# A change to a kernel

A Trainium2 kernel in raw Bass. Each change is traced through the code before it is run; then its result is given, and at the end why.

## The inputs

From the reference program:

~~~python
kernel_name = 'mk_cond_resid_d4_seqx_r8_7f607d'
~~~

The reference program's inputs, by name, type and shape:

~~~text
x: float32 [128, 32, 128]
itok_B_0_2: int32 [128]
itok_Sx32_0_1023: int32 [32, 32]
condB_uprev: float32 [128]
itok_B_0_7: int32 [128]
itok_B_0_15: int32 [128]
mask_SxS_bk0: bool [32, 32]
mask_Sx32_bk1: bool [32, 32]
L0_cond_W1: float32 [128, 32]
L0_cond_b1: float32 [32]
L0_cond_v: float32 [32]
L1_cond_Wq: float32 [128, 128]
L1_cond_bq: float32 [128]
L1_cond_Wk: float32 [128, 128]
L1_cond_bk: float32 [128]
L1_cond_Wv: float32 [128, 128]
L1_cond_bv: float32 [128]
L1_cond_Wo: float32 [128, 128]
L1_cond_bo: float32 [128]
L2_cond_wi: float32 [512, 128]
L2_cond_wo: float32 [128, 512]
L2_cond_common_wi_a: float32 [16, 128]
L2_cond_common_wi_b: float32 [512, 16]
L2_cond_common_wo_a: float32 [16, 512]
L2_cond_common_wo_b: float32 [128, 16]
L2_cond_experts_wi_a: float32 [8, 16, 128]
L2_cond_experts_wi_b: float32 [8, 512, 16]
L2_cond_experts_wo_a: float32 [8, 16, 512]
L2_cond_experts_wo_b: float32 [8, 128, 16]
L3_cond_fc1_w: float32 [512, 128]
L3_cond_fc1_b: float32 [512]
L3_cond_fc2_w: float32 [96, 512]
L3_cond_fc2_b: float32 [96]
L3_cond_experts_w: float32 [16, 32, 512]
L3_cond_experts_b: float32 [16, 32]
~~~

## The kernel

This version passes the check below. Parts that the changes do not touch are left out, as marked.

~~~python
from contextlib import ExitStack
import concourse.bass as bass
from concourse import mybir
F32 = mybir.dt.float32
F32R = mybir.dt.float32r
I32 = mybir.dt.int32
U8 = mybir.dt.uint8
ALU = mybir.AluOpType
ACT = mybir.ActivationFunctionType
AX = mybir.AxisListType
P = 128
B = 128
S = 32
D = 128
Q4 = P // S
G = 4
TOK = G * P
NBLK = B * S // TOK
ROWS = G * Q4
TILES = B // Q4
A0 = 32
TH = 3
H = 16
DH = D // H
HG = 4
H4 = H // HG
F = 512
FC = F // P
RANK = 16
E2 = 8
E3 = 16
PART = 32
SHARED = D - PART
SCALE = DH ** -0.5
NEG = -1e30
LAM_MAX, LAM_RATE, ALPHA = 10.0, 5.0, 2.0
# ... lines 37 to 40 left out
R_IA, R_IB, R_OA, R_OB, R_FB, R_END = 0, D, D + F, D + 2 * F, 2 * D + 2 * F, 3 * D + 2 * F
# ... lines 42 to 44 left out
EARLY = W_END + R_END + I_END
DMA_ROWS = [r for r in range(ROWS) if r % Q4 != Q4 - 1]
def cond_resid_kernel(nc, xt, xn, ints, bools, cols, attn_w, rank_w, ffn_w, fc2t, e3t, out):
    with ExitStack() as ctx:
        def sb(name, shape, dt=F32):
            return ctx.enter_context(nc.sbuf_tensor(name, shape, dt))
        def bank(name):
            return ctx.enter_context(nc.psum_tensor(name, [P, 512], F32))
        def sem(name):
            return ctx.enter_context(nc.semaphore(name))
# ... lines 55 to 71 left out
        def parts(name, shape):
            return sb(name + "_h", shape, F32R), sb(name + "_l", shape, F32R)
# ... lines 74 to 132 left out
        pA0, pA1, pS0, pS1, pV, pB0, pB1, pB2 = (
            bank(n) for n in ("pA0", "pA1", "pS0", "pS1", "pV", "pB0", "pB1", "pB2"))
        pS = [pS0, pS1]
        GIN = [pB1, pB2, pS0, pS1]
        WOUT = [[pB1, pA0, pB0, pB2], [pB1, pS0, pB0, pB2]]
# ... lines 138 to 155 left out
        low_ps, low_sb, lowl_sb = sem("low_ps"), sem("low_sb"), sem("lowl_sb")
        hid_ps, hid_sb, rwo_sb = sem("hid_ps"), sem("hid_sb"), [sem("rwo_sb%d" % g) for g in range(G)]
        aT_ps, aT_sb, bpair_sb, weff_ps, weff_sb = (
            sem("aT_ps"), sem("aT_sb"), sem("bpair_sb"), sem("weff_ps"), sem("weff_sb"))
# ... lines 160 to 165 left out
        def at(eng, s, value):
            if isinstance(value, int) and value <= 0:
                return
            eng.wait_ge(s, value)
        N_FFN, N_RW = 2, 1 + FC
        PREP_VEC = [0]
        def bias_steps(first, last):
            n = last - first
            def by_token(x):
                return x[:, :].unsqueeze(1).to_broadcast([P, n, S])
            def by_tile(x):
                return x[:, first:last].unsqueeze(2).to_broadcast([P, n, S])
            b, t = bias[:, first:last, :], btmp[:, first:last, :]
            return ((b, by_token(ltab), by_tile(sparse), ALU.mult),
                    (t, by_token(ntab), by_tile(dense), ALU.mult), (b, b, t, ALU.add))
# ... lines 181 to 183 left out
            def load_xT(i):
                at(sp, x1_sb, i)
                sp.dma_start(xT[:, :], xt[i]).then_inc(ld_xT, 16)
            def load_xN(i):
                at(sp, pool_ps, i)
                sp.dma_start(xN[:, :, :], xn[i]).then_inc(ld_xN, 16)
            def load_x(i):
                load_xT(i)
                load_xN(i)
            def store(i):
                at(sp, res_sb, i + 1)
                sp.dma_start(out[i], o_s[:, :, :]).then_inc(st_out, 16)
# ... lines 196 to 210 left out
            def gather(i):
                for r in DMA_ROWS:
                    if r % Q4 == 0:
                        at(sp, out_ps, G * (i - 1) + r // Q4 + 1)
                    e = sp.value_load(e2i[0:1, bass.ds(ROWS * i + r, 1)], min_val=0, max_val=E2 - 1)
                    sp.dma_start(rwo[:, r, :, :].rearrange("p c d -> p (c d)"),
                                 weff[:, bass.ds(e, 1), :, :].rearrange("p o c d -> p (o c d)")).then_inc(rwo_sb[r // Q4], 16)
# ... lines 218 to 234 left out
        def _(pool):
            ids_made = [0]
            def step(ins):
                ids_made[0] += 1
                ins.then_inc(ids_sb, 1)
                pool.wait_ge(ids_sb, ids_made[0])
            def wrap(col, width, n):
                x, t = intf[:, col:col + width], under[:, 0:width]
                step(pool.tensor_scalar(t, x, 0.0, float(n), ALU.is_lt, ALU.mult))
                step(pool.tensor_tensor(x, x, t, ALU.add))
                step(pool.tensor_scalar(x, x, 0.0, float(n - 1), ALU.max, ALU.min))
            def scorer_blocks():
                pool.memset(vblk[:, :], 0.0).then_inc(vblk_sb, 1)
                pool.wait_ge(vblk_sb, 1)
                pool.wait_ge(ld_scorer, 32)
                for q in range(Q4):
                    k = slice(S * q, S * q + S)
                    pool.tensor_copy(vblk[k, k], scorer_s[k, 1:2].to_broadcast([S, S])).then_inc(vblk_sb, 1)
                pool.wait_ge(vblk_sb, 1 + Q4)
            def indices():
                pool.wait_ge(ld_bools, 16)
                step(pool.tensor_copy(mk[:, :], bools_s[:, :].bitcast(U8)))
                pool.wait_ge(prep, P_INTS)
                wrap(I_IDX, S, S)
                step(pool.tensor_scalar(idxm[:, :], intf[:, I_IDX:I_IDX + S], 1.0, None, ALU.add))
                step(pool.tensor_tensor(idxm[:, :], idxm[:, :], mk[:, S:2 * S], ALU.mult))
                step(pool.tensor_scalar(idxm[:, :], idxm[:, :], -1.0, None, ALU.add))
                assert ids_made[0] == IDS_IDX
            def strength():
                pool.wait_ge(prep_act, 1)
                step(pool.tensor_scalar(lam[:, :], lam[:, :], LAM_MAX, 2.0, ALU.mult, ALU.min))
                step(pool.tensor_scalar(sparse[:, :], lam[:, :], 1.0, None, ALU.is_ge))
                step(pool.tensor_scalar(dense[:, :], lam[:, :], 1.0, None, ALU.is_lt))
                step(pool.tensor_tensor(dense[:, :], dense[:, :], lam[:, :], ALU.mult))
                assert ids_made[0] == IDS_LAM
            def third_layer_ids():
                wrap(I_E3, B, E3)
                step(pool.tensor_scalar(oh3[:, :], intf[0:E3 + 1, I_E3:I_E3 + B], cols_s[0:E3 + 1, C_E3:C_E3 + 1],
                                        None, ALU.is_equal))
                assert ids_made[0] == IDS_OH3
            def second_layer_ids():
                wrap(I_E2, B, E2)
                step(pool.tensor_copy(e2i[:, :], intf[:, I_E2:I_E2 + B]))
            def later_ids():
                step(pool.tensor_scalar(oh2[:, :], intf[:, I_E2:I_E2 + B], cols_s[:, C_E2:C_E2 + 1], ALPHA,
                                        ALU.is_equal, ALU.mult))
                step(pool.tensor_copy(e3i[:, :], intf[:, I_E3:I_E3 + B]))
                assert ids_made[0] == IDS_END
            def values_home():
                pool.memset(vb[:, :, :, :, :], 0.0).then_inc(prep_pool, 1)
                pool.wait_ge(prep_pool, 1)
                for q in range(Q4):
                    pool.memset(vb[S * q:S * q + S, :, :, q, DH:DH + 1], 1.0).then_inc(prep_pool, 1)
                pool.wait_ge(prep_pool, 1 + Q4)
# ... lines 289 to 294 left out
            def subtract_max(i, g):
                at(pool, mx_sb, G * i + g + 1)
                pool.tensor_tensor(sc[:, g % 2, :, :], sc[:, g % 2, :, :],
                                   rmax[:, g % 2, :].unsqueeze(2).to_broadcast([P, H, S]),
                                   ALU.subtract).then_inc(sub_sb, 1)
            def biased_x3(i):
                at(pool, x3l_sb, i + 1)
                at(pool, x3t_ps, i)
                pool.tensor_tensor(x3b[:, :].rearrange("p (r s) -> p r s", s=S),
                                   x3T[:, :].rearrange("p (r s) -> p r s", s=S),
                                   fbias[:, bass.ds(ROWS * i, ROWS)].unsqueeze(2).to_broadcast([P, ROWS, S]),
                                   ALU.add).then_inc(x3b_sb, 1)
            def expert_weights(i, part):
                if isinstance(i, int) and i == NBLK - 1:
                    pool.wait_ge(row_ps, part + 1)
                elif part == 0:
                    at(pool, fin_ps, i + 1)
                for r in range(Q4 * part, Q4 * part + Q4):
                    e = pool.value_load(e3i[0:1, bass.ds(ROWS * i + r, 1)], min_val=0, max_val=E3 - 1)
                    pool.tensor_copy(rw[:, r, :, SHARED:D],
                                     e3t_s[:, bass.ds(e, 1), :, :].rearrange("p o c n -> p (o c) n"))\
                        .then_inc(rw_sb, 1)
            def out_weights(i):
                for g in range(G):
                    at(pool, out_ps, G * (i - 1) + g + 1)
                    row = Q4 * g + Q4 - 1
                    e = pool.value_load(e2i[0:1, bass.ds(ROWS * i + row, 1)], min_val=0, max_val=E2 - 1)
                    pool.tensor_copy(rwo[:, row, :, :].rearrange("p c d -> p (c d)"),
                                     weff[:, bass.ds(e, 1), :, :].rearrange("p o c d -> p (o c d)")).then_inc(rwp_sb, 1)
            def weight_lows(to, first, width, n):
                at(pool, w_high, n)
                pool.tensor_tensor(ffn_p[1][:, to:to + width], ffn_s[:, first:first + width],
                                   ffn_p[0][:, to:to + width], ALU.subtract).then_inc(w_low, 1)
# ... lines 328 to 343 left out
            def step_of(n):
                at(pool, x3b_sb, n - 1)
                if isinstance(n, int) and n == 1:
                    pool.wait_ge(weff_sb, E2)
                    pool.wait_ge(w_low, 3)
                out_weights(n - 1)
                if isinstance(n, int) and n == 1:
                    pool.wait_ge(ld_rw, 16 * N_RW)
                subtract_max(n, 0)
# ... lines 353 to 368 left out
        def _(act):
# ... lines 370 to 374 left out
            def tanh(i):
                at(act, h_ps, i + 1)
                act.activation(th[:, :], pV[:, 0:P], ACT.Tanh, bias=scorer_s[:, 0:1]).then_inc(th_sb, 1)
            def l0_exps(i):
                at(act, l0_step, L0_STEPS * i + 3)
                act.activation(l0e[:, :, :], l0s[:, :, :], ACT.Exp).then_inc(l0_exp, 1)
            def spread_weights(i):
                at(act, l0_step, L0_STEPS * (i + 1))
                at(act, pool_ps, i)
                for q in range(Q4):
                    k = slice(S * q, S * q + S)
                    act.activation(poolP[k, :, k], poolT[k, :, :], ACT.Copy).then_inc(spread_sb, 1)
            def queries(i):
                at(act, q_ps, i + 1)
                at(act, sc_ps, HG * i)
                act.activation(qT[:, :], pA1[:, :], ACT.Identity, bias=bqk[:, 0:1]).then_inc(q_sb, 1)
            def values(i):
                at(act, v_ps, i + 1)
                for q in range(Q4):
                    part = slice(S * q, S * q + S)
                    act.activation(vb[part, :, :, q, 0:DH].rearrange("p g h d -> p (g h) d"),
                                   pV[part, :].rearrange("p (n d) -> p n d", d=DH), ACT.Copy).then_inc(v_sb, 1)
            def exps(i, g):
                t = G * i + g
                at(act, sub_sb, t + 1)
                at(act, pt_sb, t - 1)
                act.activation(ex[:, g % 2, :, :], sc[:, g % 2, :, :], ACT.Exp).then_inc(ex_sb, 1)
            def relu(i, c):
                at(act, hid_ps, FC * i + c + 1)
                act.activation(hid[:, c, :], [pB1, pB2, pB0, pB1][c][:, :], ACT.Relu).then_inc(hid_sb, 1)
            def gelu(i, c):
                at(act, g_ps, FC * i + c + 1)
                act.activation(hT[:, c, :], GIN[c][:, :], ACT.Gelu,
                               bias=cols_s[:, C_FC1B + c:C_FC1B + c + 1]).then_inc(g_sb, 1)
            def out_rows(i):
                at(act, out_ps, G * (i + 1))
                act.activation(outn[:, :, :].rearrange("p g d -> p (g d)"), pB2[:, :], ACT.Copy).then_inc(outn_sb, 1)
            def out_factor():
                act.wait_ge(aT_ps, 1)
                act.activation(aT[:, :], pA1[:, :], ACT.Copy).then_inc(aT_sb, 1)
            def expert_out(half, j):
                act.wait_ge(weff_ps, Q4 * half + j + 1)
                act.activation(weff[:, 2 * j:2 * j + 2, 2 * half:2 * half + 2, :].rearrange("p k c d -> p c k d"),
                               WOUT[half][j][:, :].rearrange("p (c k d) -> p c k d", c=2, k=2),
                               ACT.Copy).then_inc(weff_sb, 1)
            def x2_high(i):
                at(act, x2_sb, i + 1)
                act.activation(x2p[0][:, :], x2T[:, :], ACT.Copy).then_inc(x2h_sb, 1)
            def table(n, function):
                at(act, tables, 2 * n - (2 if function is ACT.Exp else 1))
                act.activation(spare[:, :], cols_s[:, C_IOTA:C_IOTA + 1], function).then_inc(tables, 1)
            def weight_highs(to, first, width):
                act.activation(ffn_p[0][:, to:to + width], ffn_s[:, first:first + width], ACT.Copy).then_inc(w_high, 1)
            def token_major(i, ps=pB0):
                at(act, x3t_ps, i + 1)
                act.activation(x3n[:, :], ps[:, :], ACT.Copy).then_inc(x3n_sb, 1)
            def next_x():
                act.wait_ge(x1_sb, 1)
                act.dma_start(xT[:, :], xt[1]).then_inc(ld_xT, 16)
                act.wait_ge(pool_ps, 1)
                act.dma_start(xN[:, :, :], xn[1]).then_inc(ld_xN, 16)
            for hg in range(HG):
                k = slice(S * hg, S * hg + S)
                act.activation(bqk[k, :], cols_s[k, C_BQ:C_BK + HG].rearrange("p (b a) -> p a b", b=2)[:, hg, :],
                               ACT.Copy).then_inc(bqk_sb, 1)
            act.wait_ge(ld_scorer, 32)
            tanh(0)
            l0_exps(0)
            act.wait_ge(busy_sb, 2)
            spread_weights(0)
            act.wait_ge(prep, P_COUNT)
            act.activation(ltab[:, :], ctab[:, :], ACT.Ln).then_inc(prep_act, 1)
            next_x()
            act.wait_ge(bqk_sb, HG)
            queries(0)
            act.activation(spare[:, :], cols_s[:, C_IOTA:C_IOTA + 1], ACT.Exp).then_inc(prep_act, 1)
            act.wait_ge(prep_act, 3)
            act.wait_ge(prep_pool, 1 + Q4)
            values(0)
            act.wait_ge(ld_ffn, 16 * N_FFN)
            weight_highs(N_EIA, W_EIA, P + F)
            exps(0, 0)
            weight_highs(N_FC1, W_FC1, F)
            exps(0, 1)
            out_factor()
            tanh(1)
            exps(0, 2)
            l0_exps(1)
            expert_out(0, 0)
            expert_out(0, 1)
            exps(0, 3)
            expert_out(0, 2)
            expert_out(0, 3)
            spread_weights(1)
            act.wait_ge(prep, P_PRODUCTS)
            weight_highs(N_I, W_I, F)
            expert_out(1, 0)
            expert_out(1, 1)
            expert_out(1, 2)
            expert_out(1, 3)
            x2_high(0)
            def step_of(n, last, next_block=True):
                queries(n)
                table(n, ACT.Exp)
                if next_block:
                    tanh(n + 1)
                if last is not None:
                    token_major(last)
                if next_block:
                    l0_exps(n + 1)
                exps(n, 0)
                values(n)
                exps(n, 1)
                relu(n - 1, 0)
                relu(n - 1, 1)
                exps(n, 2)
                relu(n - 1, 2)
                relu(n - 1, 3)
                exps(n, 3)
                table(n, ACT.Gelu)
                if next_block:
                    spread_weights(n + 1)
                out_rows(n - 1)
                x2_high(n)
                for c in range(FC):
                    gelu(n - 1, c)
            step_of(1, None)
            with act.Fori(2, NBLK - 1) as n:
                step_of(n, n - 2)
            step_of(NBLK - 1, NBLK - 3, False)
            for c in range(FC):
                relu(NBLK - 1, c)
            out_rows(NBLK - 1)
            token_major(NBLK - 2, pA1)
            for c in range(FC):
                gelu(NBLK - 1, c)
            act.wait_ge(res_sb, NBLK - 1)
            token_major(NBLK - 1)
        @block.tensor
        def _(pe):
            mm = pe.matmul
            def keep_busy(n, ps, w):
                for _ in range(n):
                    mm(ps[:, :], w[:, 0:P], w[:, 0:TOK], start=True, stop=True)
            def scorer_in(i):
                at(pe, ld_xT, 16 * (i + 1))
                at(pe, x2_sb, i - 1)
                rows = xT[:, :].rearrange("p (g q s) -> p g q s", g=G, q=Q4)
                for q in range(Q4):
                    last = mm(pV[S * q:S * q + S, 0:P], w1_s[:, 0:A0], rows[:, :, q, :], start=True, stop=True)
                last.then_inc(h_ps, 1)
            def scorer_out(i):
                at(pe, th_sb, i + 1)
                at(pe, q_sb, i)
                mm(pA1[:, 0:P], vblk[:, :], th[:, :], start=True, stop=True).then_inc(s_ps, 1)
            def pooling(i):
                at(pe, ld_xN, 16 * (i + 1))
                at(pe, spread_sb, Q4 * (i + 1))
                at(pe, k_sb, i)
                for g in range(G):
                    last = mm(pA0[:, P * g:P * g + P], xN[:, g, :], poolP[:, g, :], start=True, stop=True)
                last.then_inc(pool_ps, 1)
            def project(i, ps, w, done):
                at(pe, x1_sb, i + 1)
                mm(ps[:, :], w[:, :], x1T[:, :], start=True, stop=True).then_inc(done, 1)
            def queries(i):
                project(i, pA1, wq_s, q_ps)
            def keys(i):
                project(i, pA0, wk_s, k_ps)
            def values(i):
                at(pe, th_sb, (1 if i == 0 else min(i + 2, NBLK)) if isinstance(i, int) else i + 2)
                for g in range(G):
                    last = mm(pV[:, P * g:P * g + P], x1T[:, P * g:P * g + P], wv_s[:, :], start=True, stop=True)
                last.then_inc(v_ps, 1)
            def by_head(ps):
                return ps[:, :].rearrange("p (h g t) -> p h g t", h=H4, g=G)
            def scores(i, pair):
                if pair == 0:
                    at(pe, q_sb, i + 1)
                    at(pe, k_sb, i + 1)
                    at(pe, g_sb, FC * (i - 1))
                at(pe, sc_sb, HG * i + 2 * pair)
                pe.sem_inc(sc_begun, 1)
                last = [None, None]
                for g in range(G):
                    for q in range(Q4):
                        row = slice(P * g + S * q, P * g + S * q + S)
                        for u in range(2):
                            k = slice(S * (2 * pair + u), S * (2 * pair + u) + S)
                            last[u] = mm(by_head(pS[u])[S * q:S * q + S, :, g, :], qT[k, row], kb[k, :, row],
                                         start=True, stop=True)
                last[0].then_inc(sc_ps, 1)
                last[1].then_inc(sc_ps, 1)
            def weigh(i, hg):
                at(pe, pt_sb, HG * i + hg + 1)
                if hg == 0:
                    at(pe, v_sb, Q4 * (i + 1))
                if hg == 2:
                    at(pe, on_sb, HG * i + 2)
                w = Q4 * (DH + 1)
                for g in range(G):
                    for h4 in range(H4):
                        at_col = (hg % 2) * G * w + g * w
                        last = mm(pV[S * h4:S * h4 + S, at_col:at_col + w], pt[:, hg % 2, G * h4 + g, :],
                                  vb[:, g, H4 * hg + h4, :, :], start=True, stop=True)
                last.then_inc(pv_ps, 1)
            def attn_out(i):
                at(pe, o_sb, i + 1)
                mm(pV[:, :], wo_s[:, :], oT[:, :, :], start=True, stop=True).then_inc(wo_ps, 1)
            def parts3(ps, w, x, start, stop, low=None):
                mm(ps, w[0], x[0], start=start, stop=False)
                mm(ps, w[1], x[0], start=False, stop=False)
                if low is not None:
                    at(pe, *low)
                return mm(ps, w[0], x[1], start=False, stop=stop)
            def weight(first, c=0):
                return [w[:, first + P * c:first + P * c + P] for w in ffn_p]
            def chunk(pair, c):
                return [w[:, c, :] for w in pair]
            def whole(pair):
                return [w[:, :] for w in pair]
            HID = [pB1, pB2, pB0, pB1]
            def low(i):
                at(pe, x2h_sb, i + 1)
                at(pe, x3_sb, 2 * i - 1)
                parts3(pB0[:, :], weight(N_EIA), whole(x2p), True, True, (x2l_sb, i + 1)).then_inc(low_ps, 1)
            def hidden(i, c):
                if c == 1:
                    at(pe, res_sb, i - 1 if isinstance(i, int) and i == NBLK - 1 else i)
                if c == 2:
                    at(pe, x3n_sb, i - 1 if isinstance(i, int) and i == NBLK - 1 else i)
                if c == 3:
                    at(pe, hid_sb, FC * i + 1)
                parts3(HID[c][:, :], weight(N_I, c), whole(x2p), True, False)
            def hidden_expert(i, c):
                at(pe, low_sb, 2 * (i + 1))
                parts3(HID[c][:, :], weight(N_EIB, c), whole(lowp), False, True, (lowl_sb, i + 1)).then_inc(hid_ps, 1)
            def out_rows(i):
                at(pe, hid_sb, FC * (i + 1))
                for g in range(G):
                    at(pe, rwo_sb[g], 16 * len(DMA_ROWS) // G * (i + 1))
                    at(pe, rwp_sb, G * i + g + 1)
                    for c in range(FC):
                        for q in range(Q4):
                            tok = slice(P * g + S * q, P * g + S * q + S)
                            last = mm(pB2[S * q:S * q + S, P * g:P * g + P], hid[:, c, tok],
                                      rwo[:, Q4 * g + q, c, :], start=(c == 0), stop=(c == FC - 1))
                    last.then_inc(out_ps, 1)
            def out_turn(i):
                at(pe, outn_sb, i + 1)
                for g in range(G):
                    last = pe.transpose(pB0[:, P * g:P * g + P], outn[:, g, :], ident[:, :])
                last.then_inc(outT_ps, 1)
            def out_factor():
                pe.wait_ge(ld_ffn, 16 * N_FFN)
                pe.wait_ge(q_sb, 1)
                for c in range(FC):
                    last = pe.transpose(pA1[:, P * c:P * c + P], ffn_s[:, W_EOA + P * c:W_EOA + P * c + P],
                                        ident[:, :])
                last.then_inc(aT_ps, 1)
            def base_out(half, j):
                if half == 0 and j == 0:
                    pe.wait_ge(prep, P_WO)
                if half == 0 and j == 1:
                    pe.wait_ge(k_sb, 1)
                if half == 0 and j == 2:
                    pe.wait_ge(prep, P_PRODUCTS)
                if half == 0 and j == 3:
                    pe.wait_ge(prep, P_FBIAS)
                if half == 1 and j == 1:
                    pe.wait_ge(sc_sb, 3)
                elif half == 1:
                    pe.wait_ge(weff_sb, j + 1)
                first = 2 * half
                base = ffn_s[:, W_O + P * first:W_O + P * first + 2 * P]
                mm(WOUT[half][j][:, :], ident[:, :],
                   base.rearrange("p (c d) -> p c d", c=2).unsqueeze(2).to_broadcast([P, 2, 2, D]),
                   start=True, stop=False)
            def pairs_out(half):
                if half == 0:
                    pe.wait_ge(aT_sb, 1)
                    pe.wait_ge(bpair_sb, 3)
                for c in range(2):
                    for j in range(Q4):
                        k = slice(S * j, S * j + S)
                        first = P * (2 * half + c)
                        last = mm(WOUT[half][j][:, 2 * P * c:2 * P * c + 2 * P], aT[k, first:first + P],
                                  bpair[k, :, :], start=False, stop=(c == 1))
                        if c == 1:
                            last.then_inc(weff_ps, 1)
            def fc1(i):
                at(pe, x3_sb, 2 * (i + 1))
                for c in range(FC - 1):
                    if c == 2:
                        at(pe, sc_sb, G * NBLK if isinstance(i, int) and i == NBLK - 1 else G * (i + 2))
                    high, low_part = weight(N_FC1, c)
                    mm(GIN[c][:, :], high, x3p[0][:, :], start=True, stop=False)
                    mm(GIN[c][:, :], low_part, x3p[0][:, :], start=False, stop=False)
                at(pe, x3l_sb, i + 1)
                for c in range(FC - 1):
                    mm(GIN[c][:, :], weight(N_FC1, c)[0], x3p[1][:, :], start=False, stop=True).then_inc(g_ps, 1)
                parts3(GIN[FC - 1][:, :], weight(N_FC1, FC - 1), whole(x3p), True, True).then_inc(g_ps, 1)
            def token_major(i, ps=pB0):
                at(pe, x3b_sb, i + 1)
                if not (isinstance(i, int) and i >= NBLK - 2):
                    at(pe, low_sb, 2 * (i + 2) - 1)
                for g in range(G):
                    last = pe.transpose(ps[:, P * g:P * g + P], x3b[:, P * g:P * g + P], ident[:, :])
                last.then_inc(x3t_ps, 1)
            def final(i, g, ps=pB2):
                if g == 0:
                    at(pe, rw_sb, ROWS * (i + 1))
                    at(pe, g_sb, FC * (i + 1))
                for c in range(FC):
                    for q in range(Q4):
                        tok = slice(P * g + S * q, P * g + S * q + S)
                        last = mm(ps[S * q:S * q + S, P * g:P * g + P], hT[:, c, tok],
                                  rw[:, Q4 * g + q, c, :], start=(c == 0), stop=(c == FC - 1))
                if ps is not pB2:
                    last.then_inc(row_ps, 1)
                elif g == G - 1:
                    last.then_inc(fin_ps, 1)
            LAST = [pV, pA1, pA0, pB1]
            def final_by_chunk(i):
                at(pe, rw_sb, ROWS * (i + 1))
                at(pe, x3n_sb, i)
                at(pe, res_sb, i)
                for c in range(FC):
                    at(pe, g_sb, FC * i + c + 1)
                    for g in range(G):
                        for q in range(Q4):
                            tok = slice(P * g + S * q, P * g + S * q + S)
                            last = mm(LAST[g][S * q:S * q + S, 0:P], hT[:, c, tok],
                                      rw[:, Q4 * g + q, c, :], start=(c == 0), stop=(c == FC - 1))
                        if c == FC - 1:
                            last.then_inc(end_ps, 1)
            def factor(first, width):
                return rank_s[0:RANK, first:first + width]
            def prepare_wi():
                mm(pB0[:, :], factor(R_IA, D), factor(R_IB, F), start=True, stop=True).then_inc(prep_pe, 1)
            def prepare_wo():
                for c in range(FC):
                    last = mm(pB1[:, P * c:P * c + P], factor(R_OA + P * c, P), factor(R_OB, D), start=True, stop=True)
                last.then_inc(prep_pe, 1)
                mm(pB2[:, 0:1], wo_s[:, :], cols_s[:, C_BV:C_BV + 1], start=True, stop=True).then_inc(prep_pe, 1)
            def prepare_last_bias():
                pe.wait_ge(ids_sb, IDS_OH3)
                mm(pB2[:, P:P + B], rank_s[:, R_FB:R_END], oh3[:, :], start=True, stop=True).then_inc(prep_pe, 1)
            pe.wait_ge(busy_sb, 1)
            keep_busy(9, pS0, x2p[0])
            pe.wait_ge(ld_w1, 16)
            pe.sem_inc(fin_ps, 1)
            scorer_in(0)
            keep_busy(2, pS0, x2p[0])
            pe.wait_ge(vblk_sb, 1 + Q4)
            scorer_out(0)
            keep_busy(14, pS0, x2p[0])
            pooling(0)
            keep_busy(2, pS0, x2p[0])
            pe.wait_ge(ld_attn, 16)
            keys(0)
            queries(0)
            values(0)
            pe.wait_ge(ld_rank, 16)
            pe.wait_ge(ld_cols, 16)
            prepare_wo()
            keep_busy(3, pS0, x2p[0])
            scores(0, 0)
            keep_busy(3, pA0, x2p[0])
            prepare_wi()
            prepare_last_bias()
            keep_busy(4, pA0, x2p[0])
            scores(0, 1)
            keep_busy(3, pA0, x2p[0])
            base_out(0, 0)
            out_factor()
            pe.wait_ge(v_sb, Q4)
            scorer_in(1)
            base_out(0, 1)
            pe.wait_ge(th_sb, 2)
            weigh(0, 0)
            pe.wait_ge(aT_sb, 1)
            scorer_out(1)
            base_out(0, 2)
            base_out(0, 3)
            pairs_out(0)
            weigh(0, 1)
            base_out(1, 0)
            base_out(1, 1)
            weigh(0, 2)
            weigh(0, 3)
            base_out(1, 2)
            base_out(1, 3)
            pairs_out(1)
            pe.wait_ge(w_high, 2)
            attn_out(0)
            pe.wait_ge(weff_sb, 5)
            pooling(1)
            pe.wait_ge(weff_sb, 6)
            keep_busy(4, pS0, ffn_p[0])
            def step_of(n, last, next_block=True):
                if last is None:
                    pe.wait_ge(weff_sb, 2 * Q4)
                    pe.wait_ge(w_low, 1)
                low(n - 1)
                queries(n)
                keys(n)
                if last is not None:
                    token_major(last)
                if next_block:
                    scorer_in(n + 1)
                if last is not None:
                    final(last, 0)
                    final(last, 1)
                else:
                    pe.wait_ge(w_low, 3)
                    hidden(n - 1, 0)
                    hidden_expert(n - 1, 0)
                if next_block:
                    scorer_out(n + 1)
                if last is not None:
                    final(last, 2)
                scores(n, 0)
                if last is not None:
                    final(last, 3)
                values(n)
                if last is not None:
                    hidden(n - 1, 0)
                    hidden_expert(n - 1, 0)
                scores(n, 1)
                hidden(n - 1, 1)
                hidden_expert(n - 1, 1)
                weigh(n, 0)
                hidden(n - 1, 2)
                hidden_expert(n - 1, 2)
                weigh(n, 1)
                hidden(n - 1, 3)
                hidden_expert(n - 1, 3)
                weigh(n, 2)
                out_rows(n - 1)
                weigh(n, 3)
                if next_block:
                    pooling(n + 1)
                out_turn(n - 1)
                attn_out(n)
                fc1(n - 1)
            step_of(1, None)
            with pe.Fori(2, NBLK - 1) as n:
                step_of(n, n - 2)
            step_of(NBLK - 1, NBLK - 3, False)
            low(NBLK - 1)
            final(NBLK - 2, 0, pA0)
            final(NBLK - 2, 1, pA0)
            for c in range(FC):
                hidden(NBLK - 1, c)
                hidden_expert(NBLK - 1, c)
            final(NBLK - 2, 2, pA0)
            out_rows(NBLK - 1)
            final(NBLK - 2, 3, pA0)
            out_turn(NBLK - 1)
            token_major(NBLK - 2, pA1)
            keep_busy(2, pS0, ffn_p[0])
            fc1(NBLK - 1)
            token_major(NBLK - 1, pB0)
            final_by_chunk(NBLK - 1)
        @block.vector
        def _(dve):
            tt, ts, stt = dve.tensor_tensor, dve.tensor_scalar, dve.scalar_tensor_tensor
            def step(ins):
                PREP_VEC[0] += 1
                ins.then_inc(prep, 1)
                dve.wait_ge(prep, PREP_VEC[0])
            def prepare_pooling():
                dve.wait_ge(ld_ints, 16)
                step(dve.tensor_copy(intf[:, :], ints_s[:, :]))
                assert PREP_VEC[0] == P_INTS
                step(ts(cnt[:, :], intf[:, I_TYPE:I_TYPE + TILES], 0.0, None, ALU.is_equal))
                step(stt(neg_c[:, :], intf[:, I_TYPE:I_TYPE + TILES], 1.0, cnt[:, :], ALU.is_equal, ALU.subtract))
                dve.wait_ge(ld_cols, 16)
                mask_tokens(0, TILES)
                count_tokens(0, G)
            def mask_tokens(first, last):
                n = last - first
                step(tt(masked[:, first:last, :], cols_s[:, C_SIGN:C_SIGN + S].unsqueeze(1).to_broadcast([P, n, S]),
                        neg_c[:, first:last].unsqueeze(2).to_broadcast([P, n, S]), ALU.is_equal))
            def count_tokens(first, last):
                c = cnt[:, first:last]
                step(dve.tensor_reduce(c, masked[:, first:last, :], AX.X, ALU.add))
                step(ts(c, c, -1.0, float(S), ALU.mult, ALU.add))
            def prepare_hits():
                dve.wait_ge(ids_sb, IDS_IDX)
                step(tt(hits[:, :, :], idxm[:, :].unsqueeze(1).to_broadcast([P, S, S]),
                        cols_s[:, C_IOTA:C_IOTA + S].unsqueeze(2).to_broadcast([P, S, S]), ALU.is_equal))
            def prepare_counts():
                step(dve.tensor_reduce(ntab[:, :], hits[:, :, :], AX.X, ALU.add))
                step(ts(ctab[:, :], ntab[:, :], 1.0, None, ALU.max))
                assert PREP_VEC[0] == P_COUNT
                step(ts(ztab[:, :], ntab[:, :], -0.5, -2 * NEG, ALU.add, ALU.mult))
                step(ts(ntab[:, :], mk[:, 0:S], -1.0, None, ALU.add))
            def prepare_bias():
                dve.wait_ge(prep_act, 2)
                dve.wait_ge(ids_sb, IDS_LAM)
                step(tt(ltab[:, :], ltab[:, :], ztab[:, :], ALU.min))
                for args in bias_steps(0, G):
                    step(tt(*args))
            def later_bias(first, last):
                for args in bias_steps(first, last):
                    step(tt(*args))
            def prepare_product(first, ps, n):
                dve.wait_ge(prep_pe, n)
                dve.wait_ge(ld_ffn, 16 * N_FFN)
                w = ffn_s[:, first:first + F]
                step(stt(w, ps[:, :], ALPHA, w, ALU.mult, ALU.add))
            def prepare_biases():
                dve.wait_ge(prep_pe, 4)
                step(tt(bo_eff[:, :], pB2[:, 0:1], cols_s[:, C_BO:C_BO + 1], ALU.add))
                step(dve.tensor_copy(fbias[:, :], pB2[:, P:P + B]))
                assert PREP_VEC[0] == P_FBIAS
            def pool_weights(i, part):
                n = L0_STEPS * i
                if part == 0:
                    at(dve, s_ps, i + 1)
                    stt(l0s[:, :, :], masked[:, bass.ds(G * i, G), :], NEG,
                        pA1[:, 0:P].rearrange("p (g l) -> p g l", g=G), ALU.mult, ALU.add).then_inc(l0_step, 1)
                    at(dve, l0_step, n + 1)
                    dve.tensor_reduce(l0m[:, :], l0s[:, :, :], AX.X, ALU.max).then_inc(l0_step, 1)
                    at(dve, l0_step, n + 2)
                    tt(l0s[:, :, :], l0s[:, :, :], l0m[:, :].unsqueeze(2).to_broadcast([P, G, S]),
                       ALU.subtract).then_inc(l0_step, 1)
                    return
                at(dve, l0_exp, i + 1)
                dve.tensor_reduce(l0d[:, :], l0e[:, :, :], AX.X, ALU.add).then_inc(l0_step, 1)
                at(dve, l0_step, n + 4)
                tt(l0r[:, :], l0d[:, :], cnt[:, bass.ds(G * i, G)], ALU.mult).then_inc(l0_step, 1)
                at(dve, l0_step, n + 5)
                dve.reciprocal(l0c[:, :], l0r[:, :]).then_inc(l0_step, 1)
                at(dve, l0_step, n + 6)
                tt(l0e[:, :, :], l0e[:, :, :], l0c[:, :].unsqueeze(2).to_broadcast([P, G, S]),
                   ALU.mult).then_inc(l0_step, 1)
                at(dve, l0_step, n + 7)
                at(dve, spread_sb, Q4 * i)
                dve.transpose(poolT[:, :, :], l0e[:, :, :]).then_inc(l0_step, 1)
            def x1(i):
                at(dve, pool_ps, i + 1)
                at(dve, x2_sb, i)
                tt(x1T[:, :], pA0[:, :], xT[:, :], ALU.add).then_inc(x1_sb, 1)
            def keys(i):
                at(dve, k_ps, i + 1)
                stt(kb[:, :, :], pA0[:, :].unsqueeze(1).to_broadcast([P, H4, TOK]), bqk[:, 1:2],
                    cols_s[:, C_HEAD:C_HEAD + H4].unsqueeze(2).to_broadcast([P, H4, TOK]),
                    ALU.add, ALU.mult).then_inc(k_sb, 1)
            def score_max(i, g):
                t = G * i + g
                at(dve, sc_ps, t + 1)
                at(dve, ex_sb, t - 1)
                stt(sc[:, g % 2, :, :].rearrange("p (h g) t -> p h (g t)", h=H4),
                    pS[g % 2][:, :].rearrange("p (h t) -> p h t", h=H4), SCALE,
                    bias[:, bass.ds(G * i, G), :].rearrange("p (o g) t -> p o (g t)", o=1).to_broadcast([P, H4, P]),
                    ALU.mult, ALU.add).then_inc(sc_sb, 1)
                at(dve, sc_sb, t + 1)
                dve.tensor_reduce(rmax[:, g % 2, :], sc[:, g % 2, :, :], AX.X, ALU.max).then_inc(mx_sb, 1)
            def turn(i, g):
                t = G * i + g
                at(dve, ex_sb, t + 1)
                at(dve, pv_ps, t - 1)
                dve.transpose(pt[:, g % 2, :, :], ex[:, g % 2, :, :]).then_inc(pt_sb, 1)
            def normalise(i, pair):
                n = G // 2 * i + pair
                at(dve, pv_ps, 2 * n + 2)
                sums = pV[:, 0:2 * H * (DH + 1)].rearrange("p (n d) -> p n d", d=DH + 1)
                dve.reciprocal(rc[:, :, :, :].rearrange("p u g q -> p (u g q)"), sums[:, :, DH]).then_inc(rc_sb, 1)
                at(dve, rc_sb, n + 1)
                for u in range(2):
                    tt(on[:, :, :, 2 * pair + u, :],
                       sums[:, H * u:H * u + H, 0:DH].rearrange("p (g q) d -> p g q d", q=Q4),
                       rc[:, u, :, :].unsqueeze(3).to_broadcast([P, G, Q4, DH]), ALU.mult).then_inc(on_sb, 1)
                if pair == 0:
                    return
                at(dve, on_sb, 2 * n + 2)
                dve.transpose(oT[:, :, :], on[:, :, :, :, :].rearrange("p g q a d -> p g (q a d)")).then_inc(o_sb, 1)
            def x2(i):
                at(dve, wo_ps, i + 1)
                stt(x2T[:, :], pV[:, :], bo_eff[:, 0:1], x1T[:, :], ALU.add, ALU.add).then_inc(x2_sb, 1)
            def x2_low(i):
                at(dve, x2h_sb, i + 1)
                tt(x2p[1][:, :], x2T[:, :], x2p[0][:, :], ALU.subtract).then_inc(x2l_sb, 1)
            def rows_of(x, i):
                return x[:, bass.ds(ROWS * i, ROWS)].unsqueeze(2).to_broadcast([P, ROWS, S])
            def by_row(x):
                return x[:, :].rearrange("p (r s) -> p r s", s=S)
            def mask_low(i):
                at(dve, low_ps, i + 1)
                tt(by_row(lowm), by_row(pB0), rows_of(oh2, i), ALU.mult).then_inc(low_sb, 1)
                at(dve, low_sb, 2 * i + 1)
                dve.tensor_copy(lowp[0][:, :], lowm[:, :]).then_inc(low_sb, 1)
                at(dve, low_sb, 2 * i + 2)
                tt(lowp[1][:, :], lowm[:, :], lowp[0][:, :], ALU.subtract).then_inc(lowl_sb, 1)
            def x3(i):
                at(dve, outT_ps, i + 1)
                tt(x3T[:, :], pB0[:, :], x2T[:, :], ALU.add).then_inc(x3_sb, 1)
                at(dve, x3_sb, 2 * i + 1)
                dve.tensor_copy(x3p[0][:, :], x3T[:, :]).then_inc(x3_sb, 1)
                at(dve, x3_sb, 2 * i + 2)
                tt(x3p[1][:, :], x3T[:, :], x3p[0][:, :], ALU.subtract).then_inc(x3l_sb, 1)
            def result(i):
                at(dve, fin_ps, i + 2)
                at(dve, x3n_sb, i + 1)
                at(dve, st_out, 16 * (i + 1))
                tt(o_s[:, :, :].rearrange("p g d -> p (g d)"), pB2[:, :], x3n[:, :], ALU.add).then_inc(res_sb, 1)
            dve.memset(x2p[0][:, :].bitcast(F32), 1.0).then_inc(busy_sb, 1)
            dve.memset(poolP[:, :, :], 0.0).then_inc(busy_sb, 1)
            dve.wait_ge(busy_sb, 2)
            def result_from(i, ps):
                at(dve, x3n_sb, i + 1)
                at(dve, st_out, 16 * (i + 1))
                tt(o_s[:, :, :].rearrange("p g d -> p (g d)"), ps[:, :], x3n[:, :], ALU.add).then_inc(res_sb, 1)
            def result_of_group(g):
                at(dve, end_ps, g + 1)
                if g == 0:
                    at(dve, x3n_sb, NBLK)
                    at(dve, st_out, 16 * NBLK)
                tt(o_s[:, g, :], [pV, pA1, pA0, pB1][g][:, 0:P], x3n[:, P * g:P * g + P], ALU.add).then_inc(end_sb, 1)
            prepare_pooling()
            pool_weights(0, 0)
            pool_weights(0, 1)
            x1(0)
            prepare_hits()
            prepare_counts()
            dve.wait_ge(bqk_sb, HG)
            keys(0)
            prepare_bias()
            score_max(0, 0)
            score_max(0, 1)
            prepare_product(W_O, pB1, 1)
            assert PREP_VEC[0] == P_WO
            turn(0, 0)
            score_max(0, 2)
            prepare_product(W_I, pB0, 3)
            assert PREP_VEC[0] == P_PRODUCTS
            prepare_biases()
            turn(0, 1)
            score_max(0, 3)
            count_tokens(G, TILES)
            pool_weights(1, 0)
            turn(0, 2)
            normalise(0, 0)
            pool_weights(1, 1)
            turn(0, 3)
            normalise(0, 1)
            later_bias(G, 2 * G)
            x2(0)
            x1(1)
            x2_low(0)
            def step_of(n, last, next_block=True):
                if last is not None:
                    x2_low(n - 1)
                if last is None:
                    dve.wait_ge(ids_sb, IDS_END)
# ... lines 1033 to 1067 left out
IDS_IDX = 7
IDS_LAM = 11
IDS_OH3 = 15
IDS_END = 21
P_INTS = 1
P_COUNT = 9
P_WO = 16
P_PRODUCTS = 17
P_FBIAS = 19
L0_STEPS = 8
def kernel(**inputs):
# ... lines 1079 to 1082 left out
    def ca(x):
        return np.ascontiguousarray(x)
    def quads(x):
        return np.tile(x, (Q4, 1))
    def by_tile(x):
        return np.repeat(x.reshape(TILES, Q4).T, S, axis=0)
# ... lines 1089 to 1110 left out
    cols[0:TH * A0, C_B1] = np.tile(a["L0_cond_b1"], TH)
    cols[0:TH * A0, C_V:C_V + P] = np.tile(a["L0_cond_v"][:, None], (TH, P))
    cols[:, C_IDENT:C_END] = np.eye(P)
    attn_w = np.concatenate([np.tile(a["L0_cond_W1"], (1, TH)), a["L1_cond_Wq"].T, a["L1_cond_Wk"].T,
# ... lines 1115 to 1139 left out
    for name in arrays:
        arrays[name] = ca(arrays[name])
        args[name] = nc.dram_tensor(name + "_dram", arrays[name].shape, mybir.dt.from_np(arrays[name].dtype),
                                    kind="ExternalInput").ap()
    out = nc.dram_tensor("out_dram", (NBLK, P, G, D), F32, kind="ExternalOutput").ap()
# ... lines 1145 to 1149 left out
~~~

## The check

Each version is built for the chip and then run in the instruction-level simulator with its race detector on. The run must end, and the outputs must be finite and agree with the reference within bounds. A version can fail by a data race, a semaphore race, a deadlock, NaN or inf, wrong values, a read of memory that it has not written, or a refusal by the build. The simulator fills memory that was never written with NaN and refuses most reads of bytes that still belong to an earlier tile. The race detector takes semaphore waits and drains, with what follows from them, as order. Queue order serves between TensorE's matmuls and transposes, except in the row-tile case below; on another engine it does not order a compute instruction's write after an earlier compute instruction's read, whatever the distance. It also counts as data races, when nothing orders them, two engines on one PSUM bank and 32-partition quadrant, reads included; two matmuls from different row tiles of one tiling mode into one bank and quadrant; and two Pool instructions in which different Q7 cores both read or both write the same 16 partitions, the cores being counted from each operand's start partition. A wait on an engine's compute instruction covers its earlier compute instructions. Most reads of SBUF or PSUM bytes last written under another tensor's name are refused, padding included.

## Change 1, to the kernel above

~~~diff
--- before.py
+++ after.py
@@ -609,12 +609,13 @@
             def hidden_expert(i, c):
                 at(pe, low_sb, 2 * (i + 1))
                 parts3(HID[c][:, :], weight(N_EIB, c), whole(lowp), False, True, (lowl_sb, i + 1)).then_inc(hid_ps, 1)
-            def out_rows(i):
-                at(pe, hid_sb, FC * (i + 1))
-                for g in range(G):
+            def out_rows(i, *groups):
+                for g in groups:
                     at(pe, rwo_sb[g], 16 * len(DMA_ROWS) // G * (i + 1))
                     at(pe, rwp_sb, G * i + g + 1)
                     for c in range(FC):
+                        if g == 0:
+                            at(pe, hid_sb, FC * i + c + 1)
                         for q in range(Q4):
                             tok = slice(P * g + S * q, P * g + S * q + S)
                             last = mm(pB2[S * q:S * q + S, P * g:P * g + P], hid[:, c, tok],
@@ -810,9 +811,11 @@
                 weigh(n, 1)
                 hidden(n - 1, 3)
                 hidden_expert(n - 1, 3)
+                out_rows(n - 1, 0)
                 weigh(n, 2)
-                out_rows(n - 1)
+                out_rows(n - 1, 1, 2)
                 weigh(n, 3)
+                out_rows(n - 1, 3)
                 if next_block:
                     pooling(n + 1)
                 out_turn(n - 1)
@@ -829,7 +832,7 @@
                 hidden(NBLK - 1, c)
                 hidden_expert(NBLK - 1, c)
             final(NBLK - 2, 2, pA0)
-            out_rows(NBLK - 1)
+            out_rows(NBLK - 1, *range(G))
             final(NBLK - 2, 3, pA0)
             out_turn(NBLK - 1)
             token_major(NBLK - 2, pA1)
~~~

### Trace

1. Hunks in diff order.
 - Hunk 1: `out_rows(i)` becomes `out_rows(i, *groups)`. The single wait `at(pe, hid_sb, FC * (i + 1))` in front of all groups is removed. For `g == 0` only, a wait `at(pe, hid_sb, FC * i + c + 1)` is placed inside the `c` loop. Touched: PSUM `pB2`, SBUF `hid` and `rwo`, semaphores `hid_sb`, `rwo_sb`, `rwp_sb`, `out_ps`.
 - Hunk 2: in the PE `step_of`, group 0 moves in front of `weigh(n, 2)`, groups 1 and 2 sit between `weigh(n, 2)` and `weigh(n, 3)`, and group 3 follows `weigh(n, 3)`. Touched: order against `pV`, `pt_sb`, `on_sb`, `pv_ps`.
 - Hunk 3: the tail calls `out_rows(NBLK - 1, *range(G))`, all four groups in order.

2. Data side of hunk 1, the reads of `hid`. ACT writes `hid[:, c, :]` in `relu(i, c)`, one increment of `hid_sb` each, in order c = 0..3. For i = 0, group 0 waits for 1, 2, 3, 4 before chunks 0, 1, 2, 3. Chunk c is therefore complete before it is read. For a middle trip with i = 2 the values are 9, 10, 11, 12, and for the last block FC*(NBLK-1)+1 through +4. Groups 1 to 3 do not wait, yet they follow group 0's c = 3 wait on the same PE queue, and that wait covers all four relus. The `hid` reads are ordered.

3. The removed wait also stood in front of the writes to `pB2`. Question: what else lives in `pB2` when group 0 starts? On PE, `HID = [pB1, pB2, pB0, pB1]`, so chunk 1 of the hidden layer is accumulated in `pB2`. On ACT, `act.activation(hid[:, c, :], [pB1, pB2, pB0, pB1][c][:, :], ACT.Relu).then_inc(hid_sb, 1)` reads the whole of `pB2` for c = 1, all 128 partitions and 512 columns. The increment of `hid_sb` to FC*i + 2 is the one that says this read is finished.

4. Group 0, c = 0, i = 0 in `step_of(1, None)`. The PE lines are `at(pe, rwo_sb[0], ...)`, `at(pe, rwp_sb, 1)`, `at(pe, hid_sb, 1)`, then four matmuls into `pB2[S*q:S*q+S, 0:128]` with `start=True`. The wait for 1 covers `relu(0, 0)`, which reads `pB1`. It does not cover `relu(0, 1)`. The wait for 2 comes at c = 1, after those four matmuls have been issued. So the write overlaps, in bank, quadrants and columns 0..127, a bank that `relu(0, 1)` may still be reading. The question is whether an earlier PE wait already covers `relu(0, 1)`.

5. PE waits between `hidden_expert(n - 1, 1)`, which releases `relu(n-1, 1)`, and group 0, taken in order for n = 1.
 - `weigh(1, 0)`: `pt_sb` >= 5 and `v_sb` >= 8. `turn(1, 0)` waits for `ex_sb` 5, that is `exps(1, 0)`; `values(1)` comes next on ACT. Both precede `relu(0, 0)`.
 - `hidden(0, 2)`: `x3n_sb` >= 0, skipped; in the general trip it is `token_major` of an older block, which ACT issues before `exps(n, 0)`.
 - `hidden_expert(0, 2)` and `hidden_expert(0, 3)`: `low_sb` 2 and `lowl_sb` 1, both already needed by chunk 0.
 - `weigh(1, 1)`: `pt_sb` >= 6. `turn(1, 1)` waits for `ex_sb` 6, that is `exps(1, 1)`. ACT's order is `exps(n, 1)`, `relu(n - 1, 0)`, `relu(n - 1, 1)`, `exps(n, 2)`, so this lies before both relus.
 - `hidden(0, 3)`: `hid_sb` >= 1, only `relu(0, 0)`, because chunk 3 reuses `pB1`.
 The first wait that follows from an ACT instruction after `relu(0, 1)` is `pt_sb` >= 7 in `weigh(1, 2)`, through `exps(1, 2)`. Hunk 2 places that after group 0.

6. Could `rwo_sb` or `rwp_sb` supply the order? `out_weights(n - 1)` runs on Pool before `subtract_max(n, 0)`, with waits on `x3b_sb` n - 1, the previous block's `out_ps`, and for n = 1 `weff_sb` and `w_low`; `weff_sb` comes from `expert_out`, which ACT issues in the prologue. `gather` waits only for the previous block's `out_ps`. SP's issue order is partly left out, but the other SP waits printed are `x1_sb`, `pool_ps` and `res_sb`; the counts of `x1_sb` and `pool_ps` that could follow `relu(n-1, 1)` come from `pooling(n + 1)` onward, which PE issues after `out_rows`. `res_sb` n - 1 is itself awaited by `hidden(n - 1, 1)`, in front of `relu(n-1, 1)`. None of them follows that relu.

7. The tail. `hidden(NBLK-1, 0..3)` ends with `hid_sb` >= FC*i + 1 at c = 3, then `final(NBLK - 2, 2, pA0)`, whose `rw_sb` and `g_sb` waits belong to g == 0 only. Group 0, c = 0 again waits only for FC*i + 1, and `relu(NBLK-1, 1)` is again uncovered. The same hole is met there, without any `weigh` in between, as well as in every trip of the `Fori`.

8. Hazard class. The Trainium skill's PSUM page says two engines on one bank and quadrant at once raise a collision, which the hardware does not arbitrate, and that the guard has to be by bank and quadrant. Here the bytes overlap as well: ACT reads `pB2` columns 0..127 and PE writes them. In time, `hidden` 2 and 3 probably give `relu(n-1, 1)` room to finish, but duration is not an order; only waits and drains, with what follows from them, count.

9. Remaining places: deadlock from hunk 2. Group 0's c = 3 needs `relu(n-1, 3)`, which on ACT follows `exps(n, 2)`. That needs `sub_sb` 4n+3, hence `score_max(n, 2)` and `scores(n, 1)`, already issued, and `pt_sb` 4n+1. None of the printed waits needs `weigh(n, 2)`: `turn(n, 2)` waits for `pv_ps` 4n+1 and `normalise(n, 0)` for 4n+2, both from `weigh(n, 0)` and `weigh(n, 1)`. DVE's order within `step_of` is left out, but no printed wait closes a cycle.

10. Interleaving on PE: `weigh` writes `pV` and `out_rows` writes `pB2`, both with all 128 rows in the contraction, so no row tiles differ. Each group's accumulation per quadrant is opened and closed before the next group's `start=True` reaches `pB2`. `out_ps` still counts groups in order 0, 1, 2, 3, as `gather` and `out_weights` expect. `out_turn` still comes after group 3, and ACT's `out_rows` waits for `out_ps` G*(i+1). These close.

11. Weighing. Reads of `hid` hold, counts hold, and no cycle appears. The removed wait also protected `pB2` against `relu(i, 1)`, and its replacement at c = 0 is one relu short, first in `step_of(1, None)`. A detector that takes waits as order should report a PE write against an ACT read of `pB2`. Numbers would probably still be right, so the race is expected to be the first failure.

Verdict before the run: it fails with a data race (chance of passing: 4 in 100).

### Result

The version failed with a data race.

~~~text
PsumBankConflict: PSUM bank conflict (core 0): PE WRITE(pB2) and the earlier Activation READ(pB2) both use PSUM bank 7, partitions 0-31, and nothing orders them: the earlier instruction is Activation instruction #58 and engine PE is only synchronized with Activation instructions through #57.
Prior Instruction I-2301 : ACT Activation wait:S[hid_ps]>=2 out=[dt.float32@hid_set+512:[[2048, 128], [1, 512]]] in=[dt.float32@pB2_set:[[512, 128], [1, 512]], 0, 1, 0] func=ActivationFunctionType.Relu  update:S[hid_sb]++1
Current Instruction I-2956 :  PE Matmult wait:S[hid_sb]>=1 out=[dt.float32@pB2_set:[[512, 32], [1, 128]]] in=[dt.float32@rwo_set:[[8192, 128], [1, 128]], dt.float32@hid_set:[[2048, 128], [1, 32]]] start_tensor_calc=True stop_tensor_calc=False tile_size=(128, 32) tile_position=(0, 0) 
~~~

## Trying a fix

Steps 3 to 5 found this fault. Activation #58, `hid_ps` >= 2, is `relu(0, 1)` reading `pB2`; the PE matmul is group 0, c = 0, whose `hid_sb` >= 1 covers Activation only through #57, `relu(0, 0)`. The first chunk must wait for `FC * i + 2`, in the tail as well.

~~~diff
--- before.py
+++ after.py
@@ -616,5 +616,5 @@
                     for c in range(FC):
                         if g == 0:
-                            at(pe, hid_sb, FC * i + c + 1)
+                            at(pe, hid_sb, FC * i + max(c + 1, 2))
                         for q in range(Q4):
                             tok = slice(P * g + S * q, P * g + S * q + S)
~~~

Group 0 now waits for counts 2, 2, 3, 4 above `FC * i`, so `relu(i, 1)` has left `pB2` before its first write, in every step and in the tail. Chunks 2 and 3 keep their own waits. The repeated count adds no new dependency, since c = 1 needed it already. The remaining risk is a cycle or race from the moved groups through left-out DVE or SP lines; the printed waits show none. Chance of passing: 91 in 100.

The patched version passed the check.

The run confirms the cure in the simulator; the patched version was not run on a chip. Group 0's first write to `pB2` now comes after `relu(i, 1)`, and all three hunks of the change stay. The sentence that the repeated count adds no new dependency holds for the group as a whole only: at c = 0 the order after `relu(i, 1)` is new, and it is the cure. What is given up is the overlap of group 0's c = 0 matmuls with that relu, which the shared bank rules out anyway. The tail calls the same function, so no other place needs mending.

## Why change 1 failed

The deciding rule is in the Trainium skill's PSUM page: two engines on one bank and quadrant need an order. In the passing kernel `at(pe, hid_sb, FC * (i + 1))` stood before every group and guarded `pB2` as well as `hid`. By that page a chip would be harmed whenever the two accesses overlap, through a collision error and wrong reads; whether they overlap in time was not run.

The trace in hindsight. Steps 3 to 5 decided it, and the message confirmed their count.

Step 5 is false in one phrase: "The first wait that follows from an ACT instruction after `relu(0, 1)` is `pt_sb` >= 7". In the changed code group 0's own `hid_sb` >= 3 at c = 2, from `relu(0, 2)`, comes earlier. Both come after the c = 0 write, so the finding stands.

The further trips and the tail named in step 7 were not reported separately; the repair changes the same function, so the patched version lacks that hole too. Steps 6 and 9 rested partly on left-out SP and DVE lines. The patched version keeps the moved groups, and its pass settles step 9's deadlock doubt for the simulator.

To carry over. When one semaphore wait is split into per-chunk waits, list everything the old wait ordered, including reads of the PSUM bank and quadrants about to be overwritten, and check that some wait in front of the first such write still covers the last of those reads.
